# A change to a kernel

A Trainium2 kernel in raw Bass. Each change is traced through the code before it is run; then its result is given, and at the end why.

## The inputs

From the reference program:

~~~python
kernel_name = 'mk_flamingo_gated_d2_seqx_r4_555cb6'
~~~

The reference program's inputs, by name, type and shape:

~~~text
x: float32 [1, 2048, 256]
ctx_768: float32 [1, 1601, 192]
g_xattn: float32 [2]
g_ffn: float32 [2]
L0_xattn_Wq: float32 [256, 256]
L0_xattn_bq: float32 [256]
L0_xattn_Wkv: float32 [512, 192]
L0_xattn_bkv: float32 [512]
L0_xattn_Wo: float32 [256, 256]
L0_xattn_bo: float32 [256]
L0_ffn_gate_w: float32 [8, 256]
L0_ffn_shared_gate: float32 [512, 256]
L0_ffn_shared_up: float32 [512, 256]
L0_ffn_shared_down: float32 [256, 512]
L0_ffn_r_gate: float32 [8, 512, 256]
L0_ffn_r_up: float32 [8, 512, 256]
L0_ffn_r_down: float32 [8, 256, 512]
L1_xattn_Wq: float32 [256, 256]
L1_xattn_bq: float32 [256]
L1_xattn_Wk: float32 [192, 256]
L1_xattn_bk: float32 [256]
L1_xattn_Wv: float32 [192, 256]
L1_xattn_bv: float32 [256]
L1_xattn_W1: float32 [256, 512]
L1_xattn_b1: float32 [512]
L1_xattn_W2: float32 [512, 256]
L1_xattn_b2: float32 [256]
L1_ffn_Wg: float32 [256, 8]
L1_ffn_bg: float32 [8]
L1_ffn_W1: float32 [8, 256, 512]
L1_ffn_b1: float32 [8, 512]
L1_ffn_W2: float32 [8, 512, 256]
L1_ffn_b2: float32 [8, 256]
L1_ffn_gamma: float32 [256]
L1_ffn_beta: float32 [256]
~~~

## The kernel

This version passes the check below. Parts that the changes do not touch are left out, as marked.

~~~python
from contextlib import ExitStack
import concourse.bass as bass
from concourse import mybir
F32 = mybir.dt.float32
BF16 = mybir.dt.bfloat16
I32 = mybir.dt.int32
U32 = mybir.dt.uint32
ALU = mybir.AluOpType
ACT = mybir.ActivationFunctionType
AX = mybir.AxisListType
P = 128
S, D = 2048, 256
M, C = 1601, 192
H, DH = 16, 16
F, E = 512, 8
EPS = 1e-5
DX = D + 2
SCALE = 1.0 / DH ** 0.5
NT = S // P
KD = D // P
NC = -(-M // P)
MP = NC * P
CH = C // 2
QB = 512
NB = S // QB
TB = QB // P
HG = 4
NG = H // HG
KB = MP // 4
KLAST = M - 3 * KB
VW = 32
ROWS = 6 * DH
SHIFT = 3
STEPS = NG * NC * 2
SB = 3
RING = 6
LAG = 2
KC = KB // 4
MW = (M - 1) // 4 + 1
SAFE = 40.0
KSLOT = [0, 1, 2, 0, 1, 0]
QSLOT = [0, 1, 2, 1, 2, 2]
RUNS = [(0, 0, 0, 3), (3, 0, 1, 2), (5, 0, 2, 1)]
NL = 2 * (S // P) // 4
class Layer:
    def __init__(self, n):
        self.n = n
        self.mlp = n == 1
        self.top = n + 1
        self.slots = self.top * NT
        self.tiles = self.slots + E - 1
        self.tiles += 1 - self.tiles % 2
        self.experts = E + (n == 0)
def build(nc, a, out):
    ctx = ExitStack()
    with ctx:
        def sb(name, shape, dt=F32):
            return ctx.enter_context(nc.sbuf_tensor(name, shape, dt))
        layers = [Layer(0), Layer(1)]
        k_img = [nc.dram_tensor(f"k_img{l}", [3, DH, H, MP], BF16).ap() for l in range(2)]
        q_img = [nc.dram_tensor(f"q_img{l}", [3, DH, H, S], BF16).ap() for l in range(2)]
        shift_dram = [nc.dram_tensor(f"shift{l}", [SHIFT, H, S], BF16).ap() for l in range(2)]
        list_x = [nc.dram_tensor(f"list_x{l.n}", [(l.tiles + 1) * P, DX], F32).ap() for l in layers]
        y_tok = [nc.dram_tensor(f"y_tok{l.n}", [l.top * S, D], F32).ap() for l in layers]
        x = sb("x", [P, NT, D])
        xt = sb("xt", [P, NT, DX])
        xn = xt[:, :, 0:D]
        zero = sb("zero", [P, DX])
        dest_f = sb("dest_f", [P, 4])
        dest = sb("dest", [P, 4], U32)
        ctxT = sb("ctxT", [CH + 1, 2, MP])
        ident = sb("ident", [P, P])
        below = sb("below", [P, P])
        ones = sb("ones", [P, P])
        head_sum = sb("head_sum", [P, H])
        head_rows = sb("head_rows", [P, H], BF16)
        norms = [sb(f"norms{l}", [P, 8]) for l in range(2)]
        top2 = sb("top2", [P, 2])
        eb1 = sb("eb1", [P, E, 4])
        tops = sb("tops", [1, 4])
        unsafe = sb("unsafe", [P, 1], I32)
        iota8 = sb("iota8", [P, E])
        iota_tile = sb("iota_tile", [P, 48])
        gates = sb("gates", [P, 4])
        tgate = sb("tgate", [P, 4])
        wqkv = sb("wqkv", [P, 4, 2 * D])
        wq = wqkv[:, 0, :].rearrange("p (k d) -> p k d", d=D)
        wk = wqkv[0:CH + 1, 1, :].rearrange("p (k d) -> p k d", d=D)
        wv = wqkv[0:CH + 1, 2, :].rearrange("p (k d) -> p k d", d=D)
        bq = sb("bq", [P, KD])
        bqs = sb("bqs", [P, KD])
        w1 = sb("w1", [P, KD, 2 * D])
        b1 = sb("b1", [P, 4])
        w2 = sb("w2", [P, 4, D])
        b2 = sb("b2", [P, 2, D])
        rw = sb("rw", [P, KD, E])
        rb = sb("rb", [P, E])
        stats = sb("stats", [P, 2 * TB, 6])
        mv = sb("mv", [P, 2 * TB, 2])
        var_e = sb("var_e", [P, 2 * TB])
# ... lines 101 to 123 left out
        PROBS = at
        probs, at = [None] * RING, PROBS
        for i in range(4):
            probs[i], at = view(arena, at, [2, QB])
        for i in range(2):
            probs[4 + i] = wqkv[:, 2 * i:2 * i + 2, :]
        at = PROBS
        xnT = [None, None]
        full = [None, None]
        for i in range(2):
            xnT[i], at = view(arena, at, [KD, QB])
            full[i], at = view(arena, at, [KD, QB])
        part = [[None] * 3, [None] * 3]
        at = 0
        for i in range(2):
# ... lines 139 to 153 left out
        G = KD * F
        g_shared, at = view(arena, 0, [KD, F])
        u_shared, at = view(arena, at, [KD, F])
        d_shared, at = view(arena, at, [4, D])
        w_gate, w_up, w_down, at = [None] * 2, None, None, 3 * G
        w_gate[0], at = view(arena, at, [E, KD, F])
        w_up, at = view(arena, at, [E, KD, F])
        w_down, end_down = view(arena, at, [E, 4, D])
        DOWN_KEPT = (PROBS - at) // (4 * D)
# ... lines 163 to 175 left out
        at = 0
        rows_in = [None] * 2
        rowsT = [None] * 2
        act_g = [None] * 2
        hT = [None] * 2
        rows_out = [None] * 2
        w_now = [[None] * 2, [None] * 2]
        for i in range(2):
            rows_in[i], at = view(work, at, [DX])
            rowsT[i], at = view(work, at, [KD, P])
            act_g[i], at = view(work, at, [4, P])
            hT[i], at = view(work, at, [4, P])
            rows_out[i], at = view(work, at, [D])
        for i in range(2):
            w_now[i][0], _ = view(arena, i * G, [KD, F])
        w_now[0][1], _ = view(arena, 2 * G, [KD, F])
        w_now[1][1], at = view(work, at, [KD, F])
        at = 2 * KD * QB
        part1 = [[None] * 3, [None] * 3]
        for i in range(2):
            for j in range(3):
                part1[i][j], at = view(work, at, [KD, KB], BF16)
        full1, rest1 = [None] * 2, None
        full1[0], at = view(work, at, [KD, KB])
        full1[1], _ = view(work, 0, [KD, KB])
        rest1, _ = view(work, KD * QB, [KD, KB])
        TS = 2 * NT
# ... lines 203 to 218 left out
        ps = ctx.enter_context(nc.psum_tensor("ps", [P, 8, 512], F32))
        sems = {}
        def sem(name):
            if name not in sems:
                sems[name] = nc.alloc_semaphore(name)
            return sems[name]
        def free_semaphores():
            nc.clear_and_free_semaphores(list(sems.values()))
            nc.all_engine_barrier()
            sems.clear()
        class Chain:
            def __init__(self, eng, name):
                self.eng, self.sem, self.n = eng, sem(name), 0
            def __call__(self, ins):
                self.n += 1
                ins.then_inc(self.sem, 1)
                self.eng.wait_ge(self.sem, self.n)
        def spread(ap, n):
            return ap.rearrange("(a n) -> a n", a=1).broadcast_to([P, n])
        kept = {}
        def keep(name):
            if name not in kept:
                kept[name] = nc.alloc_semaphore(name)
            return kept[name]
# ... lines 243 to 247 left out
        def load_wk(eng, l):
            for k in range(2):
                eng.dma_start(wk[0:CH, k, :], a[f"wk{l}"][k * CH:(k + 1) * CH, :]).then_inc(s_wk[l], 16)
            eng.dma_start(wk[CH:CH + 1, 1, :], a[f"bk{l}"].rearrange("(a n) -> a n", a=1)).then_inc(s_wk[l], 16)
        def load_wv(eng, l):
            for k in range(2):
                eng.dma_start(wv[0:CH, k, :], a[f"wv{l}"][k * CH:(k + 1) * CH, :]).then_inc(s_wv[l], 16)
            eng.dma_start(wv[CH:CH + 1, 1, :], a[f"bv{l}"].rearrange("(a n) -> a n", a=1)).then_inc(s_wv[l], 16)
        def project_k(l, ko, n, bank):
            for ki in range(2):
                last = nc.tensor.matmul(ps[:, bank, 0:KB], wk[0:CH + ki, ki, ko * P:(ko + 1) * P],
                                        ctxT[0:CH + ki, ki, n * KB:(n + 1) * KB], start=(ki == 0), stop=(ki == 1))
            return last
        def norm_sums(out, sq, c):
            for t in range(4):
                for k in range(KD):
                    last = nc.tensor.matmul(out[0:c, t * H:(t + 1) * H], sq[:, k, t * c:(t + 1) * c],
                                            head_rows[:, :], start=(k == 0), stop=(k == KD - 1),
                                            skip_group_check=True)
            return last
        def store_parts(eng, img, parts, cols, rev, done):
            for j in range(3):
                eng.dma_start(img[2 - j if rev else j].rearrange("(k e) h s -> (e h) k s", k=KD)[:, :, cols],
                              parts[j]).then_inc(done, 16)
        def load_k2(eng, l, g, done):
            rows = k_img[l].rearrange("j d h s -> (j d) h s")
            for i, kj, _, n in RUNS:
                eng.dma_start(k2[i * DH:(i + n) * DH, HG * g:HG * g + HG, :],
                              rows[kj * DH:(kj + n) * DH, HG * g:HG * g + HG, :]).then_inc(done, 16)
        def load_wq(eng, l):
            for k in range(KD):
                eng.dma_start(wq[:, k, :], a[f"wq{l}"][k * P:(k + 1) * P, :]).then_inc(s_wq[l], 16)
            eng.dma_start(bq[:, :], a[f"bq{l}"]).then_inc(s_wq[l], 16)
        vbank = [(3, 0, 1)[c % 3] for c in range(4)] + [(0, 1, 3)[(c - 4) % 3] for c in range(4, NC)]
        def project_v(c, bank):
            for ki in range(2):
                last = nc.tensor.matmul(ps[:, bank, 0:D], ctxT[0:CH + ki, ki, c * P:(c + 1) * P],
                                        wv[0:CH + ki, ki, :], start=(ki == 0), stop=(ki == 1))
            return last
        def copy_v(c, bank):
            return nc.scalar.activation(v_aug[:, c, :, 0:DH], ps[:, bank, 0:D].rearrange("p (h d) -> p h d", d=DH),
                                        ACT.Copy)
        def pad_v(chain):
            chain(nc.gpsimd.memset(v_aug[:, :, :, DH:VW], 0.0))
            chain(nc.gpsimd.memset(v_aug[:, 0:NC - 1, :, DH:DH + 1], 1.0))
            chain(nc.gpsimd.memset(v_aug[0:M - (NC - 1) * P, NC - 1, :, DH:DH + 1], 1.0))
        def ones_row(pool, n=1):
            nc.gpsimd.memset(k2[ROWS:ROWS + SHIFT, 0, :], 0.0).then_inc(s_kones, 1)
            pool.wait_ge(s_kones, 2 * n - 1)
            nc.gpsimd.memset(k2[ROWS:ROWS + SHIFT, 0, 0:M], 1.0).then_inc(s_kones, 1)
            pool.wait_ge(s_kones, 2 * n)
        def spread_ones(eng, done, n=1):
            eng.wait_ge(s_kones, 2 * n)
            eng.dma_start(k2[ROWS:ROWS + SHIFT, 1:H, :],
                          k2[ROWS:ROWS + SHIFT, 0:1, :].broadcast_to([SHIFT, H - 1, MP])).then_inc(done, 16)
        def consts_dve():
            nc.vector.memset(zero[:, D:DX], float(2 * S))
            nc.vector.memset(zero[:, 0:D], 0.0).then_inc(s_zero, 1)
            nc.vector.memset(ctxT[0:CH, :, M:MP], 0.0)
            nc.vector.memset(ctxT[CH:CH + 1, 1, 0:M], 1.0)
            nc.vector.memset(ctxT[CH:CH + 1, 1, M:MP], 0.0).then_inc(s_pads, 1)
            nc.vector.memset(ones[:, :], 1.0).then_inc(s_set, 1)
            for l in range(2):
                nc.vector.memset(norms[l][:, :], 0.0).then_inc(s_set, 1)
        def consts_pool(pool):
            chain = Chain(pool, "const_chain")
            chain(nc.gpsimd.memset(ident[:, :], 0.0))
            nc.gpsimd.affine_select(out=ident[:, :], in_=ident[:, :], compare_op=ALU.not_equal, fill=1.0,
                                    base=0, pattern=[[-1, P]], channel_multiplier=1).then_inc(s_id, 1)
            chain(nc.gpsimd.memset(below[:, :], 0.0))
            nc.gpsimd.affine_select(out=below[:, :], in_=below[:, :], compare_op=ALU.is_ge, fill=1.0,
                                    base=0, pattern=[[-1, P]], channel_multiplier=1)
            nc.gpsimd.iota(iota8[:, :], pattern=[[1, E]], base=0, channel_multiplier=0,
                           allow_small_or_imprecise_dtypes=True)
            nc.gpsimd.memset(xt[:, :, D + 1:DX], 0.0)
            nc.gpsimd.iota(xt[:, :, D:D + 1].rearrange("p t a -> p (t a)"), pattern=[[P, NT]], base=0,
                           channel_multiplier=1, allow_small_or_imprecise_dtypes=True)
            nc.gpsimd.iota(iota_tile[:, :], pattern=[[P, 48]], base=0, channel_multiplier=0,
                           allow_small_or_imprecise_dtypes=True)
        def norm_rows(step, src, dst, n=TB):
            for t in range(n):
                last = nc.vector.bn_stats(stats[:, t, :], src(t))
            step(last)
            for t in range(n):
                last = nc.vector.bn_aggr(mv[:, t, :], stats[:, t, :])
            step(last)
            step(nc.vector.tensor_scalar(var_e[:, 0:n], mv[:, 0:n, 1], EPS, None, ALU.add))
            nc.vector.tensor_scalar(var_h[:, 0:n], var_e[:, 0:n], -0.5, None, ALU.mult)
            step(nc.vector.tensor_scalar(half_bits[:, 0:n], var_e[:, 0:n].bitcast(I32), 1, None,
                                         ALU.logical_shift_right))
            step(nc.vector.tensor_scalar(root_bits[:, 0:n], half_bits[:, 0:n], -1.0, float(0x5F3759DF), ALU.mult,
                                         ALU.add))
            for _ in range(3):
                step(nc.vector.tensor_tensor(newton[:, 0:n], rstd[:, 0:n], rstd[:, 0:n], ALU.mult))
                step(nc.vector.tensor_tensor(newton[:, 0:n], newton[:, 0:n], var_h[:, 0:n], ALU.mult))
                step(nc.vector.scalar_tensor_tensor(out=rstd[:, 0:n], in0=newton[:, 0:n], scalar=1.5,
                                                    in1=rstd[:, 0:n], op0=ALU.add, op1=ALU.mult))
            for t in range(n):
                last = nc.vector.tensor_scalar(dst(t), src(t), mv[:, t, 0:1], rstd[:, t:t + 1], ALU.subtract,
                                               ALU.mult)
            return last
        def layer(L):
            l = L.n
            NTL, T = L.tiles, L.slots
            s_w, s_xn, s_rs, s_m1p = sem(f"attn_weights{l}"), sem(f"xn{l}"), sem(f"rest{l}"), sem(f"mid_parts{l}")
            s_xt, s_xtc = sem(f"xn_transposed{l}"), sem(f"xnT_copied{l}")
            s_pr, s_full, s_hi, s_sp = (sem(f"projected{l}"), sem(f"full{l}"), sem(f"high_parts{l}"),
                                        sem(f"split{l}"))
            s_po = [sem(f"parts_stored{l}_{i}") for i in range(2)]
            s_v, s_va, s_vz = sem(f"v_projected{l}"), sem(f"v_copied{l}"), sem(f"v_padded{l}")
            s_bqs, s_sq, s_nrm = sem(f"bq_scaled{l}"), sem(f"squared{l}"), sem(f"norm_sums{l}")
            s_top, s_turn = sem(f"norm_top{l}"), sem(f"norm_turned{l}")
            s_k2, s_q2 = [sem(f"k2_in{l}_{g}") for g in range(NG)], [sem(f"q2_in{l}_{g}") for g in range(NG)]
            s_ctx = [sem(f"ctx_in{l}_{i}") for i in range(2)]
# ... lines 362 to 365 left out
            width = lambda n: KB if items[n][0] == "k" else QB
            def load_q2(eng, at, g, done=None):
                cols = bass.ds(at, QB)
                rows = q_img[l].rearrange("r d h s -> (r d) h s")
                for i, _, qj, n in RUNS:
                    eng.dma_start(q2[i * DH:(i + n) * DH, HG * g:HG * g + HG, :],
                                  rows[qj * DH:(qj + n) * DH, HG * g:HG * g + HG, cols]
                                  ).then_inc(done or s_q2[g], 16)
                eng.dma_start(q2[ROWS:ROWS + SHIFT, HG * g:HG * g + HG, :],
                              shift_dram[l][:, HG * g:HG * g + HG, cols]).then_inc(done or s_q2[g], 16)
            with nc.Block() as block:
                @block.sync
                def _(sp):
                    def store(n):
                        kind, b = items[n]
                        w = width(n)
                        sp.wait_ge(s_sp, n + 1)
                        store_parts(sp, (k_img if kind == "k" else q_img)[l], [part[n % 2][j][:, :, 0:w] for j in range(3)],
                                    slice(b * w, (b + 1) * w), kind == "q", s_po[n % 2])
                    if l == 0:
                        src = a["x"].rearrange("o (t p) d -> p (o t) d", p=P)
                        def load_x(b):
                            sp.dma_start(x[:, b * TB:(b + 1) * TB, :], src[:, b * TB:(b + 1) * TB, :]).then_inc(s_x[b], 16)
# ... lines 389 to 402 left out
                        for i in range(2):
                            sp.dma_start(shift_dram[i].rearrange("r h s -> (r h) s").rearrange("a (n s) -> a n s", n=4),
                                         zero[0:SHIFT * H, 0:D].bitcast(BF16).unsqueeze(1)
                                         .broadcast_to([SHIFT * H, 4, 2 * D])).then_inc(s_sz, 16)
                        spread_ones(sp, s_k2[0])
# ... lines 408 to 434 left out
                    def turned(b):
                        act.wait_ge(s_xt, b + 1)
                        nc.scalar.activation(xnT[b % 2], ps[:, 0:2, :], ACT.Copy).then_inc(s_xtc, 1)
# ... lines 438 to 455 left out
                    def values(cs):
                        for c in cs:
                            act.wait_ge(s_v, c + 1)
                            copy_v(c, vbank[c]).then_inc(s_va, 1)
# ... lines 460 to 489 left out
                def _(pe):
                    def transpose_block(b):
                        if l == 0:
                            pe.wait_ge(s_xn, b // 2 + 1)
                        if b:
                            pe.wait_ge(s_xtc, b)
                        for t in range(TB):
                            for k in range(KD):
                                last = nc.tensor.transpose(ps[:, k, t * P:(t + 1) * P],
                                                           xn[:, b * TB + t, k * P:(k + 1) * P], ident[:, :])
                        last.then_inc(s_xt, 1)
# ... lines 501 to 517 left out
                    def norm(n):
                        pe.wait_ge(s_sq, n + 1)
                        at = (4 - Q0 + n) * 4 * H
                        norm_sums(ps[:, 2, at:at + 4 * H], squares[:, n % 2, :, :], width(n) // 4).then_inc(s_nrm, 1)
                    def values(cs):
                        for c in cs:
                            if c >= 3:
                                pe.wait_ge(s_va, c - 2)
                            project_v(c, vbank[c]).then_inc(s_v, 1)
# ... lines 527 to 569 left out
                    for i in range(2):
                        last = nc.tensor.matmul(ps[0:1, 4, i * P:(i + 1) * P], top2[:, i:i + 1], ident[:, :],
                                                start=True, stop=True, skip_group_check=True)
                    last.then_inc(s_turn, 1)
                @block.vector
                def _(dve):
                    chain = Chain(dve, f"prep_chain{l}")
                    def norm_half(i):
                        if l == 0:
                            for b in range(2):
                                dve.wait_ge(s_x[2 * i + b], 16)
                        norm_rows(chain, lambda t: x[:, i * 2 * TB + t, :], lambda t: xn[:, i * 2 * TB + t, :], 2 * TB
                                  ).then_inc(s_xn, 1)
                    def item(n):
                        i, w = n % 2, width(n)
                        dve.wait_ge(s_hi, KD * (n + 1))
                        nc.vector.tensor_tensor(rest[:, :, 0:w], full[i][:, :, 0:w], part[i][0][:, :, 0:w],
                                                ALU.subtract).then_inc(s_rs, 1)
                        dve.wait_ge(s_rs, n + 1)
                        nc.vector.tensor_copy(part[i][1][:, :, 0:w], rest[:, :, 0:w]).then_inc(s_m1p, 1)
                        dve.wait_ge(s_m1p, n + 1)
                        nc.vector.tensor_tensor(part[i][2][:, :, 0:w], rest[:, :, 0:w], part[i][1][:, :, 0:w],
                                                ALU.subtract).then_inc(s_sp, 1)
                        dve.wait_ge(s_sp, n + 1)
# ... lines 594 to 619 left out
                    chain(nc.vector.tensor_tensor(tops[0:1, 2:3], tops[0:1, 0:1], tops[0:1, 1:2], ALU.mult))
                    chain(nc.vector.tensor_scalar(unsafe[0:1, :], tops[0:1, 2:3], SAFE * SAFE, None, ALU.is_gt))
                @block.gpsimd
                def _(pool):
                    if l == 0:
                        ones_row(pool)
                        consts_pool(pool)
                    for n in range(len(items)):
                        if n >= 2:
                            pool.wait_ge(s_nrm, n - 1)
                        pool.wait_ge(s_full, KD * (n + 1))
                        nc.gpsimd.tensor_tensor(squares[:, n % 2, :, 0:width(n)], full[n % 2][:, :, 0:width(n)],
                                                full[n % 2][:, :, 0:width(n)], ALU.mult).then_inc(s_sq, 1)
                        if l == 0 and n == 0:
                            pad_v(Chain(pool, "v_pad_chain"))
            s_hq, s_ms, s_mm, s_mt, s_mc, s_mo, s_md = (
                sem(f"head_q{l}"), sem(f"max_scores{l}"), sem(f"max_taken{l}"), sem(f"max_turned{l}"),
# ... lines 637 to 640 left out
            def keys_in(eng, groups):
                for g in groups:
                    if l == 1 and g == 0:
                        eng.wait_ge(s_kin[1], 64)
                    else:
                        eng.wait_ge(s_k2[g], 48 if g else 64)
            with nc.Block() as block:
                def asked(eng):
                    return eng.If(eng.value_load(unsafe[0:1, 0:1], min_val=0, max_val=1) > 0)
# ... lines 650 to 657 left out
                        def load_head(h):
                            for i, _, qj, n in RUNS:
                                sp.dma_start(q_head[i * DH:(i + n) * DH, :],
                                             q_img[l].rearrange("r d h s -> (r d) h s")
                                             [qj * DH:(qj + n) * DH, bass.ds(h, 1), :]
                                             .rearrange("p a s -> p (a s)")).then_inc(s_hq, 16)
                        def store_head(h):
                            sp.wait_ge(s_mo, h + 1)
                            for j in range(SHIFT):
                                sp.dma_start(shift_dram[l][j, bass.ds(h, 1), :]
                                             .rearrange("a (t q) -> (a t) q", q=P), max_parts[j]).then_inc(s_md, 16)
# ... lines 669 to 677 left out
                def _(pe):
                    with asked(pe):
                        keys_in(pe, [0])
                        pe.wait_ge(s_ku, 48 * (NG - 1))
                        def head(h, first):
                            pe.wait_ge(s_hq, 48 if first else h * 48 + 48)
                            for t in range(NT):
# ... lines 685 to 687 left out
                                for i in range(4):
                                    last = nc.tensor.matmul(
                                        ps[:, bank + i, 0:MW], q_head[0:ROWS, t * P:(t + 1) * P],
                                        k2[0:ROWS, bass.ds(h, 1), i * (MW - 1):i * (MW - 1) + MW]
                                        .rearrange("p a n -> p (a n)"), start=True, stop=True)
                                last.then_inc(s_ms, 1)
                            pe.wait_ge(s_mm, NT if first else h * NT + NT)
                            nc.tensor.transpose(ps[0:NT, 0, 0:P], top_neg, ident[:, :]).then_inc(s_mt, 1)
                            pe.wait_ge(s_mc, 1 if first else h + 1)
                        head(0, True)
                        with pe.Fori(1, H) as h:
                            head(h, False)
                @block.vector
                def _(dve):
                    with asked(dve):
                        def head(h, first):
                            for t in range(NT):
                                dve.wait_ge(s_ms, t + 1 if first else h * NT + t + 1)
                                nc.vector.tensor_reduce(top_neg[:, t:t + 1], ps[:, 4 * (t % 2):4 * (t % 2) + 4, 0:MW],
                                                        AX.XY, ALU.max, negate=True).then_inc(s_mm, 1)
                            dve.wait_ge(s_mt, 1 if first else h + 1)
                            nc.vector.tensor_copy(max_full, ps[0:NT, 0, 0:P]).then_inc(s_mc, 1)
# ... lines 710 to 718 left out
                            nc.vector.tensor_tensor(max_parts[2], max_rest, max_parts[1], ALU.subtract
                                                    ).then_inc(s_mo, 1)
                        head(0, True)
                        with dve.Fori(1, H) as h:
                            head(h, False)
            s_qk, s_exp, s_pv, s_u = sem(f"scores{l}"), sem(f"exps{l}"), sem(f"pv{l}"), sem(f"pv_copied{l}")
            s_copy, s_inv = sem(f"pv_saved{l}"), sem(f"sums_inverted{l}")
# ... lines 726 to 741 left out
            NO = 2 + (4 if L.mlp else 0)
            NU = NO + 3
            GP = 3
            def use(b, k):
                return (b - 1) * NU + k + 1
            def load_gate(eng, e):
                src = a["rg"] if l == 0 else a["ew1"]
                eng.dma_start(w_gate[l][:, e, :, :], src[e].rearrange("(k p) n -> p k n", p=P)).then_inc(s_e, 16)
            def load_up(eng, e):
                eng.dma_start(w_up[:, e, :, :], a["ru"][e].rearrange("(k p) n -> p k n", p=P)).then_inc(s_e, 16)
            def load_biases(eng, e):
                eng.dma_start(eb2[:, e, :], spread(a["eb2"][e], D)).then_inc(s_e, 16)
            def load_down(eng, e):
                src = a["rd"] if l == 0 else a["ew2"]
                eng.dma_start(w_down[:, e, :, :], src[e].rearrange("(k p) n -> p k n", p=P)).then_inc(s_e, 16)
            with nc.Block() as block:
# ... lines 758 to 794 left out
                    def hidden(b, f, n):
                        if f == 0:
                            for i in range(2):
                                pe.wait_ge(s_oc[i], (b + 1) * 16 * HG * NG // 2)
                        pe.wait_ge(s_read7, n - 1)
                        for k in range(KD):
                            last = nc.tensor.matmul(ps[:, 7, :], w1[:, k, f * P:(f + 1) * P], oT[:, k, :],
                                                    start=(k == 0), stop=(k == KD - 1))
                        last.then_inc(s_full7, 1)
# ... lines 804 to 816 left out
                    def tail(b, w):
                        k = 4 if L.mlp else 0
                        if L.mlp and 6 <= w < 10:
                            hidden(b - 1, w - 6, use(b, w - 6))
                        elif 10 <= w < 14:
                            pair, half = divmod(w - 10, 2)
                            output(b - 1, pair, half, use(b, k + pair))
                    def turn(b, k, out):
                        for t in range(TB):
                            last = nc.tensor.transpose(out[:, t * P:(t + 1) * P],
                                                       xn[:, b * TB + t, k * P:(k + 1) * P], ident[:, :])
                        return last
                    def logits(b, out):
                        for t in range(TB):
                            for k in range(KD):
                                last = nc.tensor.matmul(out[:, t * E:(t + 1) * E], rxT[l][b][k][:, t * P:(t + 1) * P],
                                                        rw[:, k, :], start=(k == 0), stop=(k == KD - 1),
                                                        skip_group_check=True)
                        return last
                    def route(b, w):
                        if w == 30:
                            pe.wait_ge(s_u, b * NG + 2)
                            pe.wait_ge(s_ends, b)
                            turn(b - 1, 0, ps[:, 7, :]).then_inc(s_full7, 1)
                        elif w == 32:
                            pe.wait_ge(s_read7, use(b, NO))
                            turn(b - 1, 1, ps[:, 7, :]).then_inc(s_full7, 1)
                        elif w == 34:
                            pe.wait_ge(s_read7, use(b, NO + 1))
                            logits(b - 1, ps[:, 7, :]).then_inc(s_full7, 1)
# ... lines 847 to 858 left out
                    def last_turn():
                        pe.wait_ge(s_ends, NB)
                        pe.wait_ge(s_u, NB * NG - 1)
                        for k in range(KD):
                            last = turn(NB - 1, k, ps[:, 5 + k, :])
                        last.then_inc(s_rt, 1)
                    def last_logits():
                        pe.wait_ge(s_rc, KD)
                        logits(NB - 1, ps[:, 5, :]).then_inc(s_lg, 1)
                    def counts():
                        pe.wait_ge(s_oh, NB)
                        nc.tensor.matmul(ps[:, 5, 0:T * E], below[:, :], oh[:, 0:T, :], start=True, stop=True)
                        nc.tensor.matmul(ps[:, 6, 0:T * E], ones[:, :], oh[:, 0:T, :], start=True, stop=True
                                         ).then_inc(s_cnt, 1)
                    def shared_up(b, f):
                        n = 4 * b + f
                        if n >= 2:
                            pe.wait_ge(s_hm, n - 1)
                        for i, w in enumerate([g_shared, u_shared]):
                            for k in range(KD):
                                last = nc.tensor.matmul(ps[:, 2 * (n % 2) + i, :], w[:, k, f * P:(f + 1) * P],
                                                        rxT[0][b][k], start=(k == 0), stop=(k == KD - 1))
                        last.then_inc(s_sg, 1)
# ... lines 882 to 894 left out
                    def k_item(n):
                        for ko in range(KD):
                            if n:
                                pe.wait_ge(s_kh, (n - 1) * KD + ko + 1)
                            project_k(1, ko, n, (7, 5)[ko]).then_inc(s_kp, 1)
                    def k_norm(n):
                        pe.wait_ge(s_ks, KD * (n + 1))
                        norm_sums(ps[:, 3, n * 4 * H:(n + 1) * 4 * H], squares1[n % 2], KC).then_inc(s_kn, 1)
# ... lines 903 to 953 left out
                    def last_turn():
                        act.wait_ge(s_rt, 1)
                        for k in range(KD):
                            nc.scalar.activation(rxT[l][NB - 1][k], ps[:, 5 + k, :], ACT.Copy).then_inc(s_rc, 1)
                    def shared_act(b, f):
                        n = 4 * b + f
                        act.wait_ge(s_sg, n + 1)
                        if n >= 2:
                            act.wait_ge(s_hm, n - 1)
                        ins = nc.scalar.activation(sh_act[:, n % 2, :], ps[:, 2 * (n % 2), :], ACT.Silu)
                        if b >= GP:
                            ins.then_inc(s_sa, 1)
                            return
                        if b:
                            act.wait_ge(s_sd, TB * b)
                        nc.scalar.activation(sh_hT[:, f, :], ps[:, 2 * (n % 2) + 1, :], ACT.Copy).then_inc(s_sa, 1)
                    def shared_out(b):
                        for t in range(TB):
                            n = TB * b + t
                            act.wait_ge(s_sd, n + 1)
                            if n >= 2:
                                act.wait_ge(s_sx, n - 1)
                            nc.scalar.activation(sh_y[:, n % 2, :], ps[:, (7, 4)[n % 2], 0:D], ACT.Identity,
                                                 scale=tgate[:, 2:3]).then_inc(s_sy, 1)
                    def k_item(n):
                        for ko in range(KD):
                            act.wait_ge(s_kp, n * KD + ko + 1)
                            if n >= 2 and ko == 0:
                                act.wait_ge(s_kl, n - 1)
                                act.wait_ge(s_kd[n % 2], 48)
                            src = ps[:, (7, 5)[ko], 0:KB]
                            nc.scalar.activation(full1[n % 2][:, ko, :], src, ACT.Copy).then_inc(s_kf, 1)
                            if n >= 2 and ko == 0:
                                act.wait_ge(s_kn, n - 1)
                            nc.scalar.activation(squares1[n % 2][:, ko, :], src, ACT.Square).then_inc(s_ks, 1)
                            nc.scalar.activation(part1[n % 2][0][:, ko, :], src, ACT.Copy).then_inc(s_kh, 1)
# ... lines 990 to 1014 left out
                def _(dve):
                    tg = tgate[:, l:l + 1]
                    chain = Chain(dve, f"route_chain{l}")
                    def step(_):
                        dve.drain()
                    def group(b, g):
# ... lines 1021 to 1031 left out
                        dve.drain()
                    def tail(b, now, first_group=None):
                        group(now, NG - 1)
                        k = 0
# ... lines 1036 to 1055 left out
                        def tile(tensor):
                            return lambda t: tensor[:, now * TB + t, :]
                        norm_rows(step, tile(x), tile(xn)).then_inc(s_ends, 1)
                    def turned(b):
                        for k in range(KD):
                            dve.wait_ge(s_full7, use(b + 1, NO + k))
                            nc.vector.tensor_copy(rxT[l][b][k], ps[:, 7, :]).then_inc(s_read7, 1)
# ... lines 1063 to 1113 left out
                    else:
                        for t in range(NT):
                            last = nc.vector.tensor_scalar(xn[:, t, :], xn[:, t, :], wts[:, 2, t:t + 1], None, ALU.mult)
                        last.then_inc(s_xs, 1)
                    dve.wait_ge(s_cnt, 1)
# ... lines 1119 to 1128 left out
                    incl, other = scan[i], scan[1 - i]
                    chain(nc.vector.tensor_scalar(padi[:, 0, :], incl[:, T - 1, :], float(P - 1), None, ALU.add))
                    chain(nc.vector.tensor_scalar(padi[:, 1, :], padi[:, 0, :], 7, 7, ALU.logical_shift_right,
                                                  ALU.logical_shift_left))
# ... lines 1133 to 1155 left out
                    def shared_hidden(b, f):
                        n = 4 * b + f
                        dve.wait_ge(s_sa, n + 1)
                        if f == 0:
                            dve.wait_ge(s_sd, TB * b)
                        nc.vector.tensor_tensor(sh_hT[:, f, :], sh_act[:, n % 2, :], ps[:, 2 * (n % 2) + 1, :], ALU.mult
                                                ).then_inc(s_hm, 1)
# ... lines 1163 to 1187 left out
                def _(sp):
                    def gather_heads(b, g):
                        later = g == 0 and not (b == 0)
                        sp.wait_ge(s_on, b * NG + g + 1)
                        if later:
                            sp.wait_ge(s_xup[1], b)
                        for j in range(HG):
                            h = HG * g + j
                            sp.dma_start(oT[(h % 8) * DH:(h % 8 + 1) * DH, h // 8, :],
                                         o_norm[j * VW:j * VW + DH, g % 2, :]).then_inc(s_oc[g % 2], 16)
                    def over_group(g):
                        if l == 0 and g < 3:
                            src, dst = a[("sg", "su", "sd")[g]], (g_shared, u_shared, d_shared)[g]
                            sp.dma_start(dst, src.rearrange("(k p) n -> p k n", p=P)).then_inc(s_se, 16)
                        elif l == 1 and g < 3:
                            for e in ((0, 1, 2), (3, 4, 5), (6, 7))[g]:
                                load_gate(sp, e)
# ... lines 1205 to 1210 left out
                    sp.dma_start(list_x[l].rearrange("(t p) d -> p t d", p=P),
                                 zero[:, :].unsqueeze(1).broadcast_to([P, n, DX])).then_inc(s_fill, 16)
                    for b in range(NB):
                        if b:
# ... lines 1215 to 1225 left out
                    if l == 0:
# ... lines 1227 to 1239 left out
                        for n in range(4):
                            sp.wait_ge(s_kl, n + 1)
                            store_parts(sp, k_img[1], part1[n % 2], slice(n * KB, (n + 1) * KB), False, s_kd[n % 2])
                        sp.wait_ge(s_wk[1], 48)
                        sp.wait_ge(s_wv[1], 48)
# ... lines 1245 to 1255 left out
                    sp.wait_ge(s_fill, 16)
                @block.gpsimd
                def _(pool):
                    if l == 0:
                        for b in range(GP):
                            for f in range(4):
                                n = 4 * b + f
                                pool.wait_ge(s_sa, n + 1)
                                nc.gpsimd.tensor_tensor(sh_hT[:, f, :], sh_hT[:, f, :], sh_act[:, n % 2, :], ALU.mult
                                                        ).then_inc(s_hm, 1)
                            for t in range(TB):
                                n = TB * b + t
                                pool.wait_ge(s_sy, n + 1)
                                nc.gpsimd.tensor_tensor(x[:, n, :], x[:, n, :], sh_y[:, n % 2, :], ALU.add
                                                        ).then_inc(s_sx, 1)
                    pool.wait_ge(s_slot, 1)
                    pool.wait_ge(s_fill, 16)
                    if l == 0:
                        pool.wait_ge(s_xs, 1)
                    for i in range(T):
                        nc.gpsimd.indirect_dma_start(
                            out=list_x[l], out_offset=bass.IndirectOffsetOnAxis(ap=slot[:, i:i + 1], axis=0),
                            in_=xt[:, i % NT, :], in_offset=None).then_inc(s_send, 16)
                    pool.wait_ge(s_send, 16 * T)
            s_ld = [sem(f"rows_in{l}_{i}") for i in range(2)]
            s_st = [sem(f"rows_out{l}_{i}") for i in range(2)]
            s_t, s_tc, s_gu, s_ga, s_h = (sem(f"tile_T{l}"), sem(f"tile_Tc{l}"), sem(f"tile_gu{l}"),
                                          sem(f"tile_act{l}"), sem(f"tile_h{l}"))
# ... lines 1284 to 1289 left out
            with nc.Block() as block:
                @block.sync
                def _(sp):
                    def load(i):
                        if i >= 2:
                            sp.wait_ge(s_t, i - 1)
                            sp.wait_ge(s_de, i - 1)
                        sp.dma_start(rows_in[i % 2], list_x[l][i * P:(i + 1) * P, :]).then_inc(s_ld[i % 2], 16)
# ... lines 1298 to 1301 left out
                    for i in range(2):
                        sp.wait_ge(s_ld[i], 16 * (NTL // 2 + 1 - i))
                        sp.wait_ge(s_st[i], 16 * (NTL // 2 + 1 - i))
                    for b in range(NB):
                        for k in range(L.top):
                            sp.dma_start(got[k][:, b * TB:(b + 1) * TB, :],
                                         y_tok[l][k * S + b * QB:k * S + (b + 1) * QB, :]
                                         .rearrange("(t p) d -> p t d", p=P)).then_inc(s_back[b], 16)
                    if l == 0:
# ... lines 1311 to 1321 left out
                def _(pe):
                    number = {}
                    def expert(i):
                        if i not in number:
                            number[i] = pe.value_load(tile_e[0:1, i:i + 1], min_val=0, max_val=E - 1)
                        return number[i]
                    def turn_rows(i):
                        pe.wait_ge(s_ld[i % 2], 16 * (i // 2 + 1))
                        for k in range(KD):
                            last = nc.tensor.transpose(ps[:, i % 2, k * P:(k + 1) * P],
                                                       rows_in[i % 2][:, k * P:(k + 1) * P], ident[:, :])
                        last.then_inc(s_t, 1)
                    def up(i):
# ... lines 1335 to 1337 left out
                        for n in range(2 - l):
                            pe.wait_ge((s_wg, s_wu)[n], i + 1)
                            for f in range(4):
                                for k in range(KD):
                                    last = nc.tensor.matmul(ps[:, 2 + 2 * (i % 2) + n, f * P:(f + 1) * P],
                                                            w_now[i % 2][n][:, k, f * P:(f + 1) * P],
                                                            rowsT[i % 2][:, k, :],
                                                            start=(k == 0), stop=(k == KD - 1), skip_group_check=True)
                        last.then_inc(s_gu, 1)
                    def down(i):
                        e = expert(i)
                        pe.wait_ge(s_h, i + 1)
                        if i >= 2:
                            pe.wait_ge(s_y, i - 1)
                        for k in range(4):
                            last = nc.tensor.matmul(ps[:, 6 + i % 2, 0:D], hT[i % 2][:, k, :],
                                                    w_down[:, bass.ds(e, 1), k, :].rearrange("p a n -> p (a n)"),
                                                    start=(k == 0), stop=(k == 3))
                        last.then_inc(s_dn, 1)
# ... lines 1357 to 1372 left out
                    def copy_gate(i):
                        e = act.value_load(tile_e[0:1, i:i + 1], min_val=0, max_val=E - 1)
                        if i >= 2:
                            act.wait_ge(s_gu, i - 1)
                        nc.scalar.activation(w_now[i % 2][0].rearrange("p k n -> p (k n)"),
                                             w_gate[l][:, bass.ds(e, 1), :, :].rearrange("p a k n -> p (a k n)"),
                                             ACT.Copy).then_inc(s_wg, 1)
# ... lines 1380 to 1400 left out
                def _(dve):
                    def copy_rows(i):
                        dve.wait_ge(s_t, i + 1)
                        nc.vector.tensor_copy(rowsT[i % 2], ps[:, i % 2, 0:D].rearrange("p (k n) -> p k n", n=P)
                                              ).then_inc(s_tc, 1)
                    def place(i):
                        j = i % 4
                        if i >= 4:
                            dve.wait_ge(s_st[i % 2], 16 * (i // 2 - 1))
                        token, first = rows_in[i % 2][:, D:D + 1], rows_in[i % 2][:, D + 1:DX]
                        if l == 0:
                            nc.vector.tensor_copy(dest[:, j:j + 1], token).then_inc(s_de, 1)
                        else:
                            nc.vector.tensor_scalar(dest_f[:, j:j + 1], first, tilef[:, i:i + 1], float(S),
                                                    ALU.not_equal, ALU.mult).then_inc(s_df, 1)
                            dve.wait_ge(s_df, i + 1)
# ... lines 1417 to 1434 left out
                    def copy_up(i):
                        e = dve.value_load(tile_e[0:1, i:i + 1], min_val=0, max_val=E - 1)
                        if i >= 2:
                            dve.wait_ge(s_gu, i - 1)
                        nc.vector.tensor_copy(w_now[i % 2][1].rearrange("p k n -> p (k n)"),
                                              w_up[:, bass.ds(e, 1), :, :].rearrange("p a k n -> p (a k n)")
                                              ).then_inc(s_wu, 1)
                    def finish(i):
                        if l == 1:
                            e = dve.value_load(tile_e[0:1, i:i + 1], min_val=0, max_val=E - 1)
                        dve.wait_ge(s_dn, i + 1)
                        if i >= 2:
                            dve.wait_ge(s_st[i % 2], 16 * (i // 2))
                        if l == 0:
                            nc.vector.tensor_copy(rows_out[i % 2], ps[:, 6 + i % 2, 0:D]).then_inc(s_y, 1)
                        else:
                            nc.vector.tensor_tensor(rows_out[i % 2], ps[:, 6 + i % 2, 0:D],
                                                    eb2[:, bass.ds(e, 1), :].rearrange("p a n -> p (a n)"), ALU.add
                                                    ).then_inc(s_y, 1)
# ... lines 1454 to 1473 left out
                    tg = tgate[:, 2 + l:3 + l]
                    chain = Chain(dve, f"back_chain{l}")
                    if l == 1:
                        nc.vector.tensor_scalar(gamma, gamma, tg, None, ALU.mult)
                        chain(nc.vector.tensor_scalar(beta, beta, tg, None, ALU.mult))
                    for b in range(NB):
                        ts = slice(b * TB, (b + 1) * TB)
                        dve.wait_ge(s_back[b], 16 * L.top)
                        if l == 0:
                            chain(nc.vector.scalar_tensor_tensor(
                                out=x[:, ts, :].rearrange("p t d -> p (t d)"),
                                in0=got[0][:, ts, :].rearrange("p t d -> p (t d)"), scalar=tg,
                                in1=x[:, ts, :].rearrange("p t d -> p (t d)"), op0=ALU.mult, op1=ALU.add))
                            chain(norm_rows(chain, lambda t: x[:, b * TB + t, :], lambda t: xn[:, b * TB + t, :]))
                            continue
                        for t in range(b * TB, (b + 1) * TB):
                            last = nc.vector.scalar_tensor_tensor(out=xn[:, t, :], in0=got[0][:, t, :],
                                                                  scalar=wts[:, 2, t:t + 1], in1=xn[:, t, :],
                                                                  op0=ALU.mult, op1=ALU.add)
                        chain(last)
                        for t in range(b * TB, (b + 1) * TB):
                            last = nc.vector.scalar_tensor_tensor(out=got[0][:, t, :], in0=got[1][:, t, :],
                                                                  scalar=wts[:, 1, t:t + 1], in1=xn[:, t, :],
                                                                  op0=ALU.mult, op1=ALU.add)
                        chain(last)
                        chain(norm_rows(chain, lambda t: got[0][:, b * TB + t, :], lambda t: got[0][:, b * TB + t, :]))
                        gb = gamma.unsqueeze(1).broadcast_to([P, TB, D])
                        bb = beta.unsqueeze(1).broadcast_to([P, TB, D])
                        chain(nc.vector.tensor_tensor(got[0][:, ts, :], got[0][:, ts, :], gb, ALU.mult))
                        chain(nc.vector.tensor_tensor(x[:, ts, :], x[:, ts, :], bb, ALU.add))
                        nc.vector.tensor_tensor(x[:, ts, :], x[:, ts, :], got[0][:, ts, :], ALU.add).then_inc(s_xf, 1)
                @block.gpsimd
                def _(pool):
                    for i in range(NTL):
                        pool.wait_ge(s_de, i + 1)
                        pool.wait_ge(s_y, i + 1)
                        nc.gpsimd.indirect_dma_start(
                            out=y_tok[l], out_offset=bass.IndirectOffsetOnAxis(ap=dest[:, i % 4:i % 4 + 1], axis=0),
                            in_=rows_out[i % 2], in_offset=None, bounds_check=L.top * S - 1, oob_is_err=False
                        ).then_inc(s_st[i % 2], 16)
                    if l == 0:
                        ones_row(pool, 2)
                        pad_v(Chain(pool, "v_pad_chain1"))
        for L in layers:
            layer(L)
            free_semaphores()
def layout(inputs, np):
    t = {k: np.asarray(v) for k, v in inputs.items()}
    kv = t["L0_xattn_Wkv"].reshape(H, 2, DH, C)
    bkv = t["L0_xattn_bkv"].reshape(H, 2, DH)
    swap = lambda w: np.ascontiguousarray(np.swapaxes(w, -1, -2))
    flat = np.ascontiguousarray
    col = lambda b: flat(b.reshape(-1, P).T)
    turn = lambda w: flat(np.swapaxes(w.reshape(w.shape[:-1] + (H, DH)), -1, -2)).reshape(w.shape)
    return {
        "x": flat(t["x"]), "ctxT": swap(t["ctx_768"][0]), "g_xattn": t["g_xattn"], "g_ffn": t["g_ffn"],
        "wq0": turn(swap(t["L0_xattn_Wq"])), "bq0": col(turn(t["L0_xattn_bq"])),
        "wk0": turn(swap(kv[:, 0].reshape(D, C))), "wv0": swap(kv[:, 1].reshape(D, C)),
        "bk0": turn(flat(bkv[:, 0]).reshape(D)), "bv0": flat(bkv[:, 1]).reshape(D),
        "wo": swap(t["L0_xattn_Wo"]), "bo0": t["L0_xattn_bo"],
        "rw0": swap(t["L0_ffn_gate_w"]),
        "sg": swap(t["L0_ffn_shared_gate"]), "su": swap(t["L0_ffn_shared_up"]), "sd": swap(t["L0_ffn_shared_down"]),
        "rg": swap(t["L0_ffn_r_gate"]), "ru": swap(t["L0_ffn_r_up"]), "rd": swap(t["L0_ffn_r_down"]),
        "wq1": turn(t["L1_xattn_Wq"]), "bq1": col(turn(t["L1_xattn_bq"])), "wk1": turn(t["L1_xattn_Wk"]),
        "bk1": turn(t["L1_xattn_bk"]),
        "wv1": t["L1_xattn_Wv"], "bv1": t["L1_xattn_bv"], "w1": t["L1_xattn_W1"], "b1": col(t["L1_xattn_b1"]),
        "w2": t["L1_xattn_W2"], "bo1": t["L1_xattn_b2"],
        "rw1": t["L1_ffn_Wg"], "rb1": t["L1_ffn_bg"], "ew1": t["L1_ffn_W1"], "eb1": flat(t["L1_ffn_b1"].reshape(E * 4, P).T),
        "ew2": t["L1_ffn_W2"], "eb2": t["L1_ffn_b2"], "gamma": t["L1_ffn_gamma"], "beta": t["L1_ffn_beta"],
    }
def kernel(**inputs):
    import numpy as np
    import concourse.bacc as bacc
    from concourse.bass_utils import run_bass_kernel_spmd
    nc = bacc.Bacc("TRN2", target_bir_lowering=False, num_devices=1)
    arrays = {f"in_{k}": v for k, v in layout(inputs, np).items()}
    aps = {k[3:]: nc.dram_tensor(k, v.shape, mybir.dt.from_np(v.dtype), kind="ExternalInput").ap()
           for k, v in arrays.items()}
    out = nc.dram_tensor("out_x", (1, S, D), F32, kind="ExternalOutput").ap()
    build(nc, aps, out)
    r = run_bass_kernel_spmd(nc, [arrays], core_ids=[0])
    return r.results[0]["out_x"]
~~~

## The check

Each version is built for the chip and then run in the instruction-level simulator with its race detector on. The run must end, and the outputs must be finite and agree with the reference within bounds. A version can fail by a data race, a semaphore race, a deadlock, NaN or inf, wrong values, a read of memory that it has not written, or a refusal by the build. The simulator fills memory that was never written with NaN and refuses most reads of bytes that still belong to an earlier tile.

## Change 1, to the kernel above

~~~diff
--- before.py
+++ after.py
@@ -61,7 +61,7 @@
         q_img = [nc.dram_tensor(f"q_img{l}", [3, DH, H, S], BF16).ap() for l in range(2)]
         shift_dram = [nc.dram_tensor(f"shift{l}", [SHIFT, H, S], BF16).ap() for l in range(2)]
         list_x = [nc.dram_tensor(f"list_x{l.n}", [(l.tiles + 1) * P, DX], F32).ap() for l in layers]
-        y_tok = [nc.dram_tensor(f"y_tok{l.n}", [l.top * S, D], F32).ap() for l in layers]
+        y_tok = [nc.dram_tensor(f"y_tok{l.n}", [3 * S + P, D], F32).ap() for l in layers]
         x = sb("x", [P, NT, D])
         xt = sb("xt", [P, NT, DX])
         xn = xt[:, :, 0:D]
@@ -301,7 +301,7 @@
             eng.dma_start(k2[ROWS:ROWS + SHIFT, 1:H, :],
                           k2[ROWS:ROWS + SHIFT, 0:1, :].broadcast_to([SHIFT, H - 1, MP])).then_inc(done, 16)
         def consts_dve():
-            nc.vector.memset(zero[:, D:DX], float(2 * S))
+            nc.vector.memset(zero[:, D + 1:DX], 0.0)
             nc.vector.memset(zero[:, 0:D], 0.0).then_inc(s_zero, 1)
             nc.vector.memset(ctxT[0:CH, :, M:MP], 0.0)
             nc.vector.memset(ctxT[CH:CH + 1, 1, 0:M], 1.0)
@@ -322,6 +322,8 @@
             nc.gpsimd.memset(xt[:, :, D + 1:DX], 0.0)
             nc.gpsimd.iota(xt[:, :, D:D + 1].rearrange("p t a -> p (t a)"), pattern=[[P, NT]], base=0,
                            channel_multiplier=1, allow_small_or_imprecise_dtypes=True)
+            nc.gpsimd.iota(zero[:, D:D + 1], pattern=[[0, 1]], base=2 * S, channel_multiplier=1,
+                           allow_small_or_imprecise_dtypes=True)
             nc.gpsimd.iota(iota_tile[:, :], pattern=[[P, 48]], base=0, channel_multiplier=0,
                            allow_small_or_imprecise_dtypes=True)
         def norm_rows(step, src, dst, n=TB):
@@ -1509,8 +1511,7 @@
                         pool.wait_ge(s_y, i + 1)
                         nc.gpsimd.indirect_dma_start(
                             out=y_tok[l], out_offset=bass.IndirectOffsetOnAxis(ap=dest[:, i % 4:i % 4 + 1], axis=0),
-                            in_=rows_out[i % 2], in_offset=None, bounds_check=L.top * S - 1, oob_is_err=False
-                        ).then_inc(s_st[i % 2], 16)
+                            in_=rows_out[i % 2], in_offset=None).then_inc(s_st[i % 2], 16)
                     if l == 0:
                         ones_row(pool, 2)
                         pad_v(Chain(pool, "v_pad_chain1"))
~~~

### Trace

1. The hunks in order.
 - `y_tok` grows from `L.top * S` rows (2048 for layer 0, 4096 for layer 1) to `3 * S + P` = 6272 rows for both.
 - `consts_dve` stops writing 4096.0 to `zero[:, D:DX]` and writes 0.0 to column D+1 only.
 - `consts_pool` gains an iota giving `zero[p, D]` = 4096 + p.
 - The `y_tok` scatter loses `bounds_check` and `oob_is_err=False`; its semaphore `s_st[i % 2]` is unchanged.

2. Is every byte of `zero` written? Columns 0:256 come from the memset with `s_zero`, column 257 from the DVE memset, column 256 from the new iota. All 258 are covered. The iota writes SBUF fp32, and at most 4223 is exact in fp32. Its pattern `[[0, 1]]` yields one element per partition, matching `[P, 1]`.

3. Does anyone read column D early? The shift fill reads `zero[0:SHIFT * H, 0:D]`, which excludes it. The `list_x` fill reads `zero[:, :]` on SP, in the third block. The iota runs in the first block before the Pool's `squares` work, which carries `s_sq`. PE waits `s_sq` before `norm_sums`, whose results feed the first block's end. `iota8` and `iota_tile` are also issued there without increments. The DVE and Pool writes are to disjoint columns. No early reader appears in the printed lines; the second block also stands between.

4. Which pad values reach which list rows? The fill maps `"(t p) d -> p t d"`, so row p of every tile holds token 4096 + p, first 0 and zero data. The pool waits `s_fill` at 16 before scattering real rows over them.

5. Are destinations in range? In layer 0 `place` copies the token: real rows 0..2047, pads 4096..4223. In layer 1 the factor is `float(S)` times `first != tilef`; the addition is partly left out, but the sizes agree with token plus that product. A pad gives 4096 + p, or 6144 + p, at most 6271. The tensor has rows 0..6271, so nothing is out of bounds. A pad formerly had first 4096 and always differed; now it may equal expert 0, which only chooses the lower spare region.

6. Do pad rows damage results? `got[k]` loads `y_tok` rows `k * S + b * QB` up to `L.top * S`, at most 4095. Spare rows start at 4096 and are never read. Zero inputs through the experts stay finite. The values are safe.

7. Can one DMA name a row twice? The Trainium skill (DMA page) asks for unique indices within an indirect scatter. Pads in one tile differ by p, and real rows are distinct. This closes for one DMA.

8. Can two DMAs name the same row? Layer 0 has 16 + 7 = 23 tiles, layer 1 has 32 + 7 = 39. Every partly filled expert tile carries pads at its high p, so two such tiles share row 4096 + 127 in layer 0. Tiles after the last used one are wholly pads and, in layer 0, write all of 4096..4223. Formerly all these were dropped by the bound.

9. What orders scatter i behind scatter i-1? The pool does `wait_ge(s_de, i + 1)`, `wait_ge(s_y, i + 1)`, then issues. `finish(i)` waits `s_st[i % 2]` for `16 * (i // 2)`.
 - i = 0 and 1: no `s_st` wait.
 - i = 20: `s_st[0]` at 160, ten even scatters, so scatter 18 has landed; nothing about scatter 19.
 - i = 21: `s_st[1]` at 160, scatter 19 landed; nothing about scatter 20.
 - i = 22: `s_st[0]` at 176, scatter 20 landed; nothing about 21.
 `place(i)` waits at `16 * (i // 2 - 1)`, which is weaker. Adjacent scatters stay open together. SP's final `s_st` waits only follow all of them.

10. Does the shared Pool queue order them? The Trainium skill's DMA page says two DMAs through one engine or queue are not ordered in their writes, and that the completion semaphore is the ordering. Scatter 21 and scatter 22 therefore write the same spare rows unordered whenever both contain pads, as with spare trailing tiles. In the earlier version the rows of adjacent scatters were disjoint.

11. Other effects: `s_st` counts are unchanged, so no wait starves; SBUF use is unchanged.

12. Weighing. Bounds, initialisation and values all close. The open fault is the write-after-write between neighbouring scatters on rows 4096 and up. It leaves outputs intact, so only a row-level race check would report it, and how that check treats indirect rows is uncertain. The forecast is a data race at adjacent padded tiles, with a real possibility of passing.

Verdict before the run: it fails with a data race (chance of passing: 46 in 100).

### Result

The version failed with a data race.

~~~text
RaceCondition: Single-core race (core 0)
WRITE(y_tok0) without proper synchronization with prior op WRITE(y_tok0) that updates rows_out0_1 to 160, but this WRITE only waited on rows_out0_1 >= 144. Both are SDMA packets (numbered per (queue, engine) ring, over the whole run, in the order their producers registered them): prior is packet #35 on SWDGE queue 0 (qPoolDynamic) engine 11; current is packet #36 on SWDGE queue 0 (qPoolDynamic) engine 11: same ring (engine 11), but no packet from #35 up to (not including) #36 carries DMB or WB, and a bit on the later packet itself orders nothing before it. Remedy: DMB or WB on the earlier pack [cut]
Prior Instruction I-11535 :  PL DMACopy out=[dt.float32@y_tok0_set:[[256, 6272], [1, 256]]] in=[dt.float32@work_set+3332:[[5632, 128], [1, 256]], dt.uint32@dest_set+3:[[4, 128], [1, 1]], R[Pool_last_index_11533]] queue=qPoolDynamic mode=Copy oob_is_err=True cce_op=AluOpType.bypass single_packet=False ant_dge_precooked=False  update:S[rows_out0_1]+=16
Current Instruction I-11540 :  PL DMACopy out=[dt.float32@y_tok0_set:[[256, 6272], [1, 256]]] in=[dt.float32@work_set+1538:[[5632, 128], [1, 256]], dt.uint32@dest_set:[[4, 128], [1, 1]], R[Pool_last_index_11538]] queue=qPoolDynamic mode=Copy oob_is_err=True cce_op=AluOpType.bypass single_packet=False ant_dge_precooked=False  update:S[rows_out0_0]+=16
~~~

## Trying a fix

Steps 9 and 10 found this fault. The prior scatter is 19 (`rows_out0_1` to 160, `dest_set+3`); the current is 20 (`dest_set`), behind `finish(19)`'s wait for 144. A repair must make each scatter await its predecessor; dropping only the pads again would undo the change.

~~~diff
--- before.py
+++ after.py
@@ -1510,4 +1510,6 @@
                         pool.wait_ge(s_de, i + 1)
                         pool.wait_ge(s_y, i + 1)
+                        if i:
+                            pool.wait_ge(s_st[(i - 1) % 2], 16 * ((i - 1) // 2 + 1))
                         nc.gpsimd.indirect_dma_start(
                             out=y_tok[l], out_offset=bass.IndirectOffsetOnAxis(ap=dest[:, i % 4:i % 4 + 1], axis=0),
~~~

Scatter 20 now waits for `rows_out0_1` at 160, and by induction every scatter follows all earlier ones, in both layers. The counts are reachable: scatter i - 1 is already issued, and the next increment of that semaphore comes from scatter i + 1, after the wait. No final count changes. The remaining risk is layer 1, which the first run never reached, with its pad destinations resting partly on left-out lines. Chance of passing: 90 in 100.

The patched version passed the check.

The run confirms that the added wait clears the report and that both layers finish with outputs within bounds; the patched version was not run on a chip. The patch cures the fault by ordering all scatters. It gives up the overlap of neighbouring scatters, also where their rows are disjoint and no order is needed. The try's "must" was too strong: the waits already place scatter i behind every scatter up to i - 2, so separate spare rows for even and odd tiles would also keep neighbouring scatters apart (not run). That layer 1's pads stay in range rests partly on left-out lines; the passing run agrees with it.

## Why change 1 failed

The deciding rule is in the Trainium skill's DMA page: one queue does not order two writes, and a completion semaphore does. Before the change `bounds_check=L.top * S - 1` dropped the pads, so neighbouring scatters landed on disjoint rows and needed no such wait.

On a chip the unordered writes are real, but the printed reads of `y_tok[l]` stop at row `L.top * S - 1`, so the output should be unharmed (not run).

The trace in hindsight. The forecast was right. Step 9 decided it: its line for i = 20, "nothing about scatter 19", is exactly the reported pair, and its counts recompute (160, 160 and 176). Step 10 picked scatters 21 and 22 as its example; that pair is unordered too, but the message names another.

Step 12 says "only a row-level race check would report it". The runs support this: a check on the whole output pattern would also have refused the kernel before the change, whose `y_tok` scatters had the same waits and which passed. The result settles step 12's doubt whether the check sees these indirect writes.

Step 5 rested partly on the left-out addition in `place` and on a guess about `tilef`. The patched version ran through layer 1 and passed, which agrees with its range but does not show which spare region layer 1's pads took.

To carry over. When a scatter's dropped padding rows become real spare rows, check whether neighbouring scatters now share rows. If they do, look for a completion wait on the immediately preceding scatter; the waits by buffer parity here cover the scatters up to two back, but not that one.
